# A change to a kernel

A Trainium2 kernel in raw Bass. Each change is traced through the code before it is run; then its result is given, and at the end why.

## The inputs

The reference program's inputs, by name, type and shape:

~~~text
L0_attn_a_x: float32 [8, 512, 256]
L0_attn_a_Wq: float32 [256, 1024]
L0_attn_a_Wk: float32 [256, 2048]
L0_attn_a_Wv: float32 [256, 2048]
L0_attn_a_Wb: float32 [256, 16]
L0_attn_a_Wa: float32 [256, 8]
L0_attn_a_A_log: float32 [8]
L0_attn_a_dt_bias: float32 [8]
L0_attn_a_conv_q_w: float32 [1024, 1, 4]
L0_attn_a_conv_k_w: float32 [2048, 1, 4]
L0_attn_a_conv_v_w: float32 [2048, 1, 4]
L0_attn_a_Wg: float32 [256, 1024]
L0_attn_a_norm_w: float32 [128]
L0_attn_a_Wo: float32 [1024, 256]
L0_attn_b_Wq: float32 [256, 2048]
L0_attn_b_Wk: float32 [256, 512]
L0_attn_b_Wv: float32 [256, 512]
L0_attn_b_Wg: float32 [2048, 4]
L0_attn_b_Wd: float32 [512, 4]
L0_attn_b_Wo: float32 [2048, 256]
L0_ffn_W1: float32 [512, 256]
L0_ffn_b1: float32 [512]
L0_ffn_W2: float32 [512, 512]
L0_ffn_b2: float32 [512]
L0_ffn_W3: float32 [256, 512]
L0_ffn_b3: float32 [256]
~~~

## The kernel

This version passes the check below. Parts that the changes do not touch are left out, as marked.

~~~python
from contextlib import ExitStack
import numpy as np
import concourse.bass as bass
from concourse import mybir
ACT = mybir.ActivationFunctionType
ALU = mybir.AluOpType
F32 = mybir.dt.float32
F32R = mybir.dt.float32r
AX_X = mybir.AxisListType.X
P = 128
B, L, D = 8, 512, 256
KD = D // P
TT = L // P
H = 8
NJ = 2
C = 64
# ... lines 17 to 23 left out
HKV, G = 4, 4
UNREACHED = 1.0e28
NLEV = 7
# ... lines 27 to 66 left out
        self.eng, self.sem, self.n, self.base = eng, sem, 0, 0
# ... lines 68 to 77 left out
def build_tables(nc, io, sems):
    BH = B * H
    with ExitStack() as ctx:
        def sb(name, shape, dtype=F32):
            return ctx.enter_context(nc.sbuf_tensor(name, shape, dtype))
# ... lines 83 to 87 left out
        heads = sb("t_heads", [C, 2 * H])
        x = sb("t_x", [P, TT, D])
        xn = sb("t_xn", [P, TT, D])
# ... lines 91 to 260 left out
NB = 6
def delta_rule(nc, io, sems):
    with ExitStack() as ctx:
        def sb(name, shape, dtype=F32):
            return ctx.enter_context(nc.sbuf_tensor(name, shape, dtype))
# ... lines 266 to 275 left out
        x_hi, x_lo = (sb(f"g_x_{i}", [P, KD, L], F32R) for i in ("hi", "lo"))
        w_hi, w_lo = (two(f"g_w_{i}", [P, KD, NB, P], F32R) for i in ("hi", "lo"))
# ... lines 278 to 296 left out
        U = two("g_U", [P, NC, P])
# ... lines 298 to 306 left out
        at = two("g_at", [P, NC, C])
# ... lines 308 to 317 left out
        on = sb("g_on", [P, TT, P])
        oT = sb("g_oT", [P, L])
# ... lines 320 to 345 left out
        def _(sp):
            sp.dma_start(const[:], io["consts"]).then_inc(s["d_const"], 16)
            sp.dma_start(norm_w[:], io["norm_w"]).then_inc(s["d_const"], 16)
            def store(u):
                sp.wait_ge(s["d_oT"], u + 1)
                sp.dma_start(io["oT_d"][bass.ds(u, 1)].rearrange("a p l -> p (a l)"), oT[:]).then_inc(s["d_store"], 16)
            def weights(h, par):
                for i, piece in enumerate((w_hi, w_lo)):
                    sp.dma_start(piece[par][:].rearrange("p k n c -> p (k n) c").bitcast(F32),
                                 io["ws_d"][bass.ds(h, 1), i:i + 1].rearrange("a i p n c -> p (a i n) c")).then_inc(s[f"d_w{par}"], 16)
                sp.dma_start(taps[par][:], io["taps"][bass.ds(h, 1)].rearrange("a p n t -> p (a n) t")).then_inc(s[f"d_w{par}"], 16)
# ... lines 357 to 368 left out
            with sp.Fori(0, B) as b:
                sp.wait_ge(s["d_xsplit"], 2 * b + 1)
                sp.dma_start(xT[:], io["xT_d"][bass.ds(b, 1)].rearrange("a p k l -> p (a k) l")).then_inc(s["d_xT"], 16)
# ... lines 372 to 379 left out
        def _(pe):
            M = nc.tensor
# ... lines 382 to 390 left out
            def transposes(bank, src, n, sem):
                dst = by_chunk(bank)
                for c in range(n):
                    mm = M.transpose(dst[:, c, :], src(c), ident)
                mm.then_inc(sem, 1)
# ... lines 396 to 415 left out
            def lev_un(u, l, hf):
                pe.wait_ge(s["d_nus"], NL2 * u + 2 * l + hf + 1)
                for c in range(HC):
                    rows = C if l == NLEV - 1 and c else P
                    mm = M.matmul(lev[hf][0:rows, c, 0:C], T[0:rows, hf * HC + c, 0:rows], nu[0:rows, hf * HC + c, :], start=True, stop=True)
                mm.then_inc(s["d_un"], 1)
            def lev_T(u, o, l, hf):
                pe.wait_ge(s["d_U"], NL2 * u + 1 + 2 * l + hf + 1)
                for c in range(HC):
                    rows = C if l == NLEV - 2 and c else P
                    mm = M.transpose(lev[hf][0:rows, c, 0:rows], U[o][0:rows, hf * HC + c, 0:rows], ident[0:rows, 0:rows])
                mm.then_inc(s["d_T"], 1)
            def chain_ks(u, par, c):
                pe.wait_ge(s["d_S"], (NC - 1) * u + c)
                M.matmul(chn[:, 0, :], knT[par][:, c, :], S[c % 2][:], start=True, stop=True).then_inc(s["d_ks"], 1)
            def chain_u(u, par, c):
# ... lines 432 to 436 left out
                M.matmul(chn[:, 1, :], U[par][:, c, :], bv[par][:, 0, :] if c == 0 else R[:], start=True, stop=True).then_inc(s["d_u"], 1)
            def chain_s(u, par, c, made):
# ... lines 439 to 444 left out
                if c < NC - 1:
                    M.matmul(chn[:, 2, :], kend[par][:, c, :], us[:], start=True, stop=True).then_inc(s["d_ds"], 1)
                dst = ob[(c % 2) * C:(c % 2 + 1) * C, c // 2, :]
# ... lines 448 to 457 left out
            def turn(u, par, pair, b, own=True, inverse=True):
                o = 1 - par
                made = u + 1 if inverse else u
                rows = lambda x: x[:].rearrange("p (c t) j -> p c (t j)", c=NC)
# ... lines 462 to 475 left out
                if own:
                    pe.wait_ge(s["d_gm"], u + 1)
                    pe.wait_ge(s["d_L"], 2 * u + 2)
                    M.matmul(dm_b[:], rep[:, 1, :], gsum[:, 1], start=True, stop=True).then_inc(s["d_dm"], 1)
# ... lines 480 to 482 left out
                if own:
                    M.matmul(dmt_b[:], rep[:, 2, :], gsum[:, 0], start=True, stop=True).then_inc(s["d_dm"], 1)
                for l in range(1, 5):
# ... lines 486 to 497 left out
                    if own and l == 1:
                        pe.wait_ge(s["d_exp"], 3 * u + 1)
                        M.matmul(gam_b[:], rep[:, 0, :], gsum[:, 0], start=True, stop=True).then_inc(s["d_dm"], 1)
# ... lines 501 to 552 left out
                if own:
                    pe.wait_ge(s["d_qsq"], u + 1)
                    pe.wait_ge(s["d_knT"], 2 * u + 2)
                    dst = by_chunk(kq_b, C)
# ... lines 557 to 559 left out
                    for hf in (0, 1):
                        dst = by_chunk(gram_b[hf])
# ... lines 562 to 575 left out
        def _(act):
            A = nc.scalar.activation
            def silu(u, n):
                act.wait_ge(s["d_conv"], 5 * u + 1 + n + 1)
                dst = {K0: kT[:, :, 0], K1: kT[:, :, 1], V0: vT[:, :, 0], V1: vT[:, :, 1], QB: qT[:]}[n]
                if n == QB:
                    act.wait_ge(s["d_qg"], u + 1)
                A(dst, conv[n % 2][:], ACT.Silu).then_inc(s["d_silu"], 1)
            def first_tap(u, par, n):
                act.wait_ge(s["d_silu"], 5 * u + max(n, 1))
                act.wait_ge(s["d_proj"], NB * u + 1 + n + 1)
                A(conv[n % 2][:], BANK[n][:], ACT.Copy, scale=taps[par][:, n, CONV - 1:CONV]).then_inc(s["d_tap"], 1)
            def copy_u(u, c):
                act.wait_ge(s["d_u"], NC * u + c + 1)
                A(us[:], chn[:, 1, :], ACT.Copy).then_inc(s["d_us"], 1)
            def copy_T(u, l, hf):
                act.wait_ge(s["d_T"], NT2 * u + 2 * l + hf + 1)
                if l == 0:
                    A(half(T, hf), lev[hf][:], ACT.Copy).then_inc(s["d_Tc"], 1)
                elif l == NLEV - 2:
                    A(half(T, hf)[0:C, :, 0:C], lev[hf][0:C, :, 0:C], ACT.Copy).then_inc(s["d_Tc"], 1)
                else:
                    A(blk(half(T, hf), l, 0), blk(lev[hf][:], l, 0), ACT.Copy).then_inc(s["d_Tc"], 1)
            def turn(u, par, pair=None, own=True, inverse=True):
# ... lines 600 to 605 left out
                if own:
                    act.wait_ge(s["d_dm"], 3 * u + 1)
                    A(dm[:].rearrange("p c n -> p (c n)"), dm_b[:], ACT.Exp).then_inc(s["d_exp"], 1)
                if inverse:
                    copy_T(u, 0, 1)
                if own:
                    act.wait_ge(s["d_dm"], 3 * u + 2)
                    A(dmt[:].rearrange("p c n -> p (c n)"), dmt_b[:], ACT.Exp).then_inc(s["d_exp"], 1)
                    first_tap(u, par, K1)
                for l in range(1, 5):
# ... lines 616 to 619 left out
                    if own and l == 1:
                        act.wait_ge(s["d_dm"], 3 * u + 3)
                        act.wait_ge(s["d_qg"], u + 1)
                        A(gam[:], gam_b[:], ACT.Exp).then_inc(s["d_exp"], 1)
# ... lines 624 to 643 left out
                A(osq[:], ob[:], ACT.Square).then_inc(s["d_osq"], 1)
                if own:
                    silu(u, QB)
                    act.wait_ge(s["d_kss"], u + 1)
                    A(ssd[:], ss[:], ACT.Sqrt).then_inc(s["d_ksd"], 1)
                    act.wait_ge(s["d_qtr"], u + 1)
                    A(sqq[:].rearrange("p m n -> p (m n)"), qtr_b[:], ACT.Square).then_inc(s["d_qsq"], 1)
                for hf in (0, 1):
                    if inverse:
                        copy_T(u, 5, hf)
                    if own:
                        act.wait_ge(s["d_kntr"], 2 * u + 1 + hf)
                        A(half(knT[par], hf), by_chunk(kntr_b[hf]), ACT.Copy).then_inc(s["d_knT"], 1)
                act.wait_ge(s["d_oden"], u + 1)
                A(osd[:], oden[:], ACT.Sqrt).then_inc(s["d_osd"], 1)
                if own:
                    act.wait_ge(s["d_proj"], NB * u + 1 + NB)
                    act.wait_ge(s["d_oT"], u + 2)
                    A(gate[par][:], BANK[GB][:], ACT.Silu).then_inc(s["d_gate"], 1)
# ... lines 663 to 670 left out
        def _(dve):
# ... lines 672 to 675 left out
            def convolve(u, par, n, first, last):
                y, x = conv[n % 2], BANK[n]
                for k in range(first, last):
# ... lines 679 to 681 left out
                    else:
                        dve.wait_ge(ch.sem, ch.base + conv_link[0])
# ... lines 684 to 695 left out
            def lev_add(u, o, l, hf):
                dst = blk(half(U[o], hf), l, 1)
                if l == 0:
# ... lines 699 to 701 left out
                    V.tensor_tensor(dst, dst, packed(half(nu, hf), l), ALU.add).then_inc(s["d_U"], 1)
                else:
                    dve.wait_ge(s["d_un"], NT2 * u + 2 * (l - 1) + hf + 1)
                    rows = C if l == NLEV - 1 else P
                    V.tensor_tensor(dst[0:rows], dst[0:rows], packed(lev[hf][:, :, 0:C], l)[0:rows], ALU.add).then_inc(s["d_U"], 1)
            def chain_R(u, par, c):
                dve.wait_ge(s["d_ks"], (NC - 1) * u + c)
                V.scalar_tensor_tensor(out=R[:], in0=chn[:, 0, :], scalar=ctab[par][:, 0, c:c + 1], in1=bv[par][:, c, :],
                                       op0=ALU.mult, op1=ALU.add).then_inc(s["d_R"], 1)
            def chain_S(u, par, c):
# ... lines 712 to 714 left out
                else:
                    ins = V.scalar_tensor_tensor(out=S[(c + 1) % 2][:], in0=S[c % 2][:], scalar=ctab[par][:, 1, c:c + 1], in1=chn[:, 2, :],
                                                 op0=ALU.mult, op1=ALU.add)
                ins.then_inc(s["d_S"], 1)
            def finish_a(u, par):
                dve.wait_ge(s["d_osq"], u + 1)
                ch.link(V.tensor_reduce(oss[:], osq[:], AX_X, ALU.add))
                V.scalar_tensor_tensor(out=oden[:], in0=oss[:], scalar=1.0 / P, in1=qden[par][:], op0=ALU.mult, op1=ALU.add).then_inc(s["d_oden"], 1)
# ... lines 723 to 726 left out
            def finish_c(u, par):
                dve.wait_ge(s["d_ot"], u + 1)
                dve.wait_ge(s["d_store"], 16 * u + 17)
                V.scalar_tensor_tensor(out=oT[:], in0=chn[:].rearrange("p m n -> p (m n)"), scalar=norm_w[:], in1=gate[par][:],
                                       op0=ALU.mult, op1=ALU.mult).then_inc(s["d_oT"], 1)
            def turn(u, par, pair=None, own=True, inverse=True, base=None):
                ch.turn(u * PER if base is None else base)
                o = 1 - par
                if own:
# ... lines 736 to 738 left out
                    ch.link(V.tensor_tensor(g_parts[C:P, :], g_low[par][C:P, :], g_parts[C:P, :], ALU.subtract))
# ... lines 740 to 801 left out
                if own:
                    dve.wait_ge(s["d_qsq"], u + 1)
                    ch.link(V.tensor_reduce(ssq[:], sqq[:], AX_X, ALU.add))
# ... lines 805 to 809 left out
                if own:
                    dve.wait_ge(s["d_kq"], u + 1)
                    dve.wait_ge(s["d_dp"], 2 * u + 2)
                    V.tensor_tensor(at[par][:], by_chunk(kq_b, C), dmt[:], ALU.mult).then_inc(s["d_at"], 1)
# ... lines 814 to 819 left out
            for t in (oT, knT[0], kend[0], bv[0], U[0], knT[1], kend[1], bv[1]):
# ... lines 821 to 825 left out
            with dve.Fori(0, B) as b:
# ... lines 827 to 832 left out
        def _(pool):
            G = nc.gpsimd
            def split_x(b):
# ... lines 836 to 839 left out
                G.tensor_tensor(flat(x_hi), flat(xT), one, ALU.mult).then_inc(s["d_xsplit"], 1)
                pool.wait_ge(s["d_xsplit"], 2 * b + 2)
                G.tensor_tensor(flat(x_lo), flat(xT), flat(x_hi), ALU.subtract).then_inc(s["d_xsplit"], 1)
# ... lines 843 to 862 left out
            for t in (U[1], Lm, T, at[0], at[1], qg[0], qg[1], gate[0], gate[1], ctab[0], ctab[1]):
# ... lines 864 to 874 left out
            with pool.Fori(0, B) as b:
# ... lines 876 to 880 left out
          "d_proj", "d_tap", "d_rep", "d_xsplit", "d_gm0", "d_gm", "d_dm", "d_exp", "d_conv", "d_silu", "d_gate", "d_ktr", "d_ksq", "d_kss", "d_ksd",
          "d_kn", "d_kntr", "d_knT", "d_qtr", "d_qsq", "d_vtr", "d_bv", "d_kq", "d_at", "d_gram", "d_L", "d_init", "d_dp",
          "d_kend", "d_qg", "d_nu", "d_nus", "d_un", "d_U", "d_T", "d_Tc",
          "d_ks", "d_R", "d_u", "d_us", "d_ds", "d_S", "d_o", "d_osq", "d_oden", "d_osd", "d_on", "d_ot", "d_oT", "d_dve"]
def feed_forward(nc, io, sems, p, src, dst, delta_out):
    with ExitStack() as ctx:
        def sb(name, shape, dtype=F32):
            return ctx.enter_context(nc.sbuf_tensor(f"{p}_{name}", shape, dtype))
        def ps(name, shape):
            return ctx.enter_context(nc.psum_tensor(f"{p}_{name}", shape, F32))
        def parts(name, shape):
            return tuple(sb(f"{name}_{i}", shape, F32R) for i in ("hi", "lo"))
        s = {n: sems[f"{p}_{n}"] for n in FFN_SEMS}
# ... lines 894 to 906 stand in the diff
        stats, mv, rstd, eps = sb("stats", [P, TT, 6]), sb("mv", [P, TT, 2]), sb("rstd", [P, TT]), sb("eps", [P, 1])
        mark, start = sb("mark", [P, 1]), sb("start", [P, 1])
# ... lines 909 to 922 stand in the diff
            with eng.Fori(0, (B - 4) // 2) as bp:
                for par in (1, 0):
                    body(bp * 2 + 2 - par, par, False, 2)
            body(B - 3, 1, False, 2)
            body(B - 2, 0, False, 1)
            body(B - 1, 1, False, 0)
        block = ctx.enter_context(nc.Block())
        @block.sync
# ... lines 931 to 938 stand in the diff
            def rows_of(name):
# ... lines 940 to 968 stand in the diff
            store(B - 1, 1)
            sp.wait_ge(s["out"], 16 * B)
        @block.tensor
        def _(pe):
            M = nc.tensor
            def product(out, terms):
                n = 0
                for hi, lo, moving_hi, moving_lo in terms:
                    for a, c in ((hi, moving_hi), (lo, moving_hi), (hi, moving_lo)):
# ... lines 978 to 990 stand in the diff
                pe.wait_ge(s["xn"], b + 1)
                for k in range(KD):
                    for m in range(TT):
                        mm = M.transpose(xps[k][:, m * P:(m + 1) * P], xn[:, m, k * P:(k + 1) * P], ident[:])
                    mm.then_inc(s["tr"], 1)
            def layer_one(b, first):
                pe.wait_ge(s["x_hi"], KD * b + KD)
                pe.wait_ge(s["x_lo"], KD * b + KD)
                for n in range(N1):
                    if not first:
                        pe.wait_ge(s["h2v" if n % 2 else "h2a"], 2 * b - 2 + n // 2 + 1)
                    at = slice(n * P, (n + 1) * P)
                    product(hid[n][:], [(w1[0][:, k, at], w1[1][:, k, at], x_hi[:, k, :], x_lo[:, k, :]) for k in range(KD)]).then_inc(s["l1"], 1)
            def layer_two(n):
# ... lines 1005 to 1016 stand in the diff
                if first:
# ... lines 1018 to 1036 stand in the diff
            layer_three(B - 1)
        @block.scalar
        def _(act):
            A = nc.scalar.activation
            def norm(b):
                act.wait_ge(s["mv"], b + 1)
                A(rstd[:], mv[:, :, 1], ACT.Sqrt, bias=eps[:]).then_inc(s["std"], 1)
            def columns(b):
# ... lines 1045 to 1104 stand in the diff
            V = nc.vector
            ch = Chain(dve, s["dve"])
            ADD = 2 if delta_out else 0
            PER = TT + 1 + TT + ADD
            def norm(b, par):
                ch.turn(b * PER)
                dve.wait_ge(s[f"x{par}"], 8 * b - 8 * par + 16)
                for i in range(ADD):
                    dve.wait_ge(s["wo"], 2 * b + 1 + i)
                    t = x[par][:, 2 * i:2 * i + 2, :]
                    ch.link(V.tensor_tensor(t, t, wide[i][:], ALU.add))
                V.memset(mark[:], 0.0).then_inc(s["xin"], 1)
                for m in range(TT):
# ... lines 1118 to 1120 left out
                    ins = V.bn_aggr(mv[:, m, :], stats[:, m, :])
                ins.then_inc(s["mv"], 1)
                dve.wait_ge(s["std"], b + 1)
                ch.link(V.reciprocal(rstd[:], rstd[:]))
                for m in range(TT):
                    ch.link(V.tensor_scalar(xn[:, m, :], x[par][:, m, :], mv[:, m, 0:1], rstd[:, m:m + 1], ALU.subtract, ALU.mult))
                V.memset(mark[:], 0.0).then_inc(s["xn"], 1)
                assert ch.n == PER
            def columns(b):
                for k in range(KD):
                    dve.wait_ge(s["x_hi"], KD * b + k + 1)
                    V.tensor_tensor(x_lo[:, k, :], xps[k][:], x_hi[:, k, :], ALU.subtract).then_inc(s["x_lo"], 1)
            def relu(b, n, bias, done, free, first, sem):
# ... lines 1134 to 1140 stand in the diff
            def result(b, par):
                dve.wait_ge(s["xb"], b + 1)
                for i in (0, 1):
                    dve.wait_ge(s["l3"], 2 * b + 1 + i)
                    t = xb[par][:, 2 * i:2 * i + 2, :]
                    V.tensor_tensor(t, t, wide[i][:], ALU.add).then_inc(s["y"], 1)
# ... lines 1147 to 1175 stand in the diff
        @block.gpsimd
        def _(pool):
# ... lines 1178 to 1187 stand in the diff
            def keep(b, par, first):
                pool.wait_ge(s["xin"], b + 1)
                if not first:
                    pool.wait_ge(s["out"], 16 * b - 16)
                G.tensor_tensor(xb[par][:], x[par][:], b3[:].unsqueeze(1).to_broadcast([P, TT, D]), ALU.add).then_inc(s["xb"], 1)
            def turn(b, par, first, more):
                for n in range(N1):
# ... lines 1195 to 1221 stand in the diff
        def sb(name, shape):
            return ctx.enter_context(nc.sbuf_tensor(f"a_{name}", shape, F32))
        def ps(name, shape):
            return ctx.enter_context(nc.psum_tensor(f"a_{name}", shape, F32))
        s = {n: sems[f"a_{n}"] for n in ATTN_SEMS}
        const = sb("const", [P, NCONST])
        cc = {k: const[:, lo:hi] for k, (lo, hi) in CONSTS.items()}
        ident = cc["ident"]
        NQ, NK = HKV * G, HKV
        GW = G * P + 2 * P
        SCALE = float(P) ** -0.5
        TAIL = TT - 1
        wqT, wvT = sb("wqT", [P, NQ, D]), sb("wvT", [P, NK, D])
# ... lines 1235 to 1237 left out
        wo = sb("wo", [P, G, D])
        xin, x, xn = sb("xin", [P, TT, D]), sb("x", [P, TT, D]), sb("xn", [P, TT, D])
# ... lines 1240 to 1244 left out
        bias = sb("bias", [P, TT, L])
# ... lines 1246 to 1248 left out
        low = [sb(f"low{i}", [P, TT]) for i in (0, 1)]
# ... lines 1250 to 1253 left out
        oT = sb("oT", [P, G, L])
# ... lines 1255 to 1261 left out
        first = [0, L, 2 * L - P, 3 * L - 3 * P]
        block = ctx.enter_context(nc.Block())
        def loop(eng, turn, before=None, after=None):
# ... lines 1265 to 1272 left out
            with eng.Fori(0, B - 1) as b:
                batch(b, False)
            batch(B - 1, True)
        @block.sync
        def _(sp):
            rows = lambda ap: ap.rearrange("a (m p) d -> p (a m) d", p=P)
            def load_x(b):
                sp.dma_start(xin[:], rows(io[src][bass.ds(b, 1)])).then_inc(s["xin"], 16)
            def load_w(n):
                sp.dma_start(w[:], io["w_groups"][bass.ds(n, 1)].rearrange("a p k n -> p (a k) n")).then_inc(s["w"], 16)
            def load_wo(n):
                sp.dma_start(wo[:], io["wo_b"][bass.ds(n * G * P, G * P)].rearrange("(g p) d -> p g d", p=P)).then_inc(s["wo"], 16)
# ... lines 1285 to 1291 left out
            def before(b, last):
                if not last:
                    sp.wait_ge(s["xn"], b + 1)
# ... lines 1295 to 1302 left out
            def after(b, last):
                sp.wait_ge(s["xadd"], 2 * HKV * b + 2 * HKV + 1)
                sp.dma_start(rows(io[dst][bass.ds(b, 1)]), x[:]).then_inc(s["out"], 16)
            loop(sp, turn, before, after)
            sp.wait_ge(s["out"], 16 * B + 1)
            sp.wait_ge(s["w"], 16 * B * HKV + 16)
            sp.wait_ge(s["wo"], 16 * B * HKV + 16)
        @block.tensor
        def _(pe):
            M = nc.tensor
            def pro_transposes(b):
                pe.wait_ge(s["xn"], b + 1)
                for k, bank in ((0, pa), (1, pb)):
                    for m in range(TT):
                        mm = M.transpose(bank[:, m * P:(m + 1) * P], xn[:, m, k * P:(k + 1) * P], ident)
                    mm.then_inc(s["tr"], 1)
            def pro_rows(b):
                pe.wait_ge(s["xTa"], b + 1)
                pe.wait_ge(s["xTv"], b + 1)
                for bank, wt in ((pa, wqg), (pb, wvd)):
                    for k in range(KD):
                        mm = M.matmul(bank[0:HKV, :], wt[:, k, :], xT[:, k, :], start=(k == 0), stop=(k == KD - 1))
                mm.then_inc(s["rows"], 1)
            def pro_spread(b, half):
# ... lines 1327 to 1331 left out
                for bank, n in ((pa, 2 * half), (pb, 2 * half + 1)):
                    M.matmul(bank[:], cc["pick_group"][0:HKV, n * P:(n + 1) * P], krow[:], start=True, stop=True).then_inc(s["spread"], 1)
            def query(t, g):
# ... lines 1335 to 1338 left out
                for k in range(KD):
                    mm = M.matmul(qbank(g)[:], w[:, k, g * P:(g + 1) * P], xT[:, k, :], start=(k == 0), stop=(k == KD - 1))
                mm.then_inc(s["q"], 1)
            def scores(t, g):
                pe.wait_ge(s["qT"], G * t + g + 1)
                for i in range(TT):
                    j = g * TT + i
                    pe.wait_ge(s["lg"], G * TT * t + max(j, 1))
                    M.matmul(sc[i % 2][:, 0:width(i)], qT[g % 2][:, i * P:(i + 1) * P], kT[:, 0:width(i)], start=True, stop=True).then_inc(s["sc"], 1)
            def flag_rows(t):
                pe.wait_ge(s["fl"], t + 1)
                pe.wait_ge(s["vt"], t + 1)
                for i in range(TAIL):
                    mm = M.transpose(pb[0:TAIL, i * P:(i + 1) * P], fl[:, i, :], ident)
                mm.then_inc(s["ftr"], 1)
            def turn_probs(t, g):
                pe.wait_ge(s["nrm"], G * t + g + 1)
                for k in range(TT):
                    bank, at = place[k]
                    for i in range(k, TT):
                        mm = M.transpose(tp[bank][:, at + (i - k) * P:at + (i - k + 1) * P], pr[g % 2][:, i, k * P:(k + 1) * P], ident)
                    if k != 2:
                        mm.then_inc(s["ptr"], 1)
            def values(t, g):
                pe.wait_ge(s["pta"], 2 * G * t + 2 * g + 2)
                pe.wait_ge(s["ptv"], G * t + g + 1)
                pe.wait_ge(s["oT"], G * t + g + 1)
                for k in range(TT):
                    M.matmul(out[:, k * P:L], v[:, k, :], pt[:, first[k]:first[k] + L - k * P], start=(k == 0), stop=False)
                if g == 0:
                    pe.wait_ge(s["frow"], t + 1)
                M.matmul(out[:, 0:TAIL * P], vtail[:], frow[:], start=False, stop=True).then_inc(s["pv"], 1)
            def turn(b, n, t, nxt):
                pe.wait_ge(s["w"], 16 * t + 16)
                pe.wait_ge(s["xadd"], 2 * t + 1)
                for k in range(KD):
                    mm = M.matmul(pa[:], w[:, k, G * P:(G + 1) * P], xT[:, k, :], start=(k == 0), stop=(k == KD - 1))
# ... lines 1376 to 1381 left out
                for m in range(TT):
                    for k in range(KD):
                        mm = M.matmul(pb[:, m * P:(m + 1) * P], xT[:, k, m * P:(m + 1) * P], w[:, k, (G + 1) * P:GW], start=(k == 0), stop=(k == KD - 1))
# ... lines 1385 to 1387 left out
                for m in range(1, TT):
                    mm = M.matmul(pb[0:TAIL, 0:P], cc["tails"][:, m * TAIL:(m + 1) * TAIL], v[:, m, :], start=(m == 1), stop=(m == TT - 1))
# ... lines 1390 to 1411 left out
                pe.wait_ge(s["wo"], 16 * t + 16)
                pe.wait_ge(s["oT"], G * t + G + 1)
                for bank, ms in ((pa, (0, 1)), (pb, (2, 3))):
                    for j, m in enumerate(ms):
                        for g in range(G):
                            mm = M.matmul(bank[:, j * D:(j + 1) * D], oT[:, g, m * P:(m + 1) * P], wo[:, g, :], start=(g == 0), stop=(g == G - 1))
# ... lines 1418 to 1433 left out
        def _(act):
            A = nc.scalar.activation
            def pro_std(b):
                act.wait_ge(s["mv"], b + 1)
                A(rstd[:], mv[:, :, 1], ACT.Sqrt, bias=eps[:]).then_inc(s["std"], 1)
            def pro_columns(b):
                act.wait_ge(s["tr"], 2 * b + 1)
                A(xT[:, 0, :], pa[:], ACT.Copy).then_inc(s["xTa"], 1)
            def pro_gate(b):
                act.wait_ge(s["gc"], b + 1)
                A(sig[:], sig[:], ACT.Exp, scale=-1.0).then_inc(s["sig"], 1)
            def pro_keep(b):
                for half in (0, 1):
                    act.wait_ge(s["spread"], 4 * b + 2 * half + 1)
                    A(kb[:, 2 * half, :], pa[:], ACT.Copy).then_inc(s["kba"], 1)
# ... lines 1449 to 1453 left out
            def evac(t, g):
                act.wait_ge(s["ptr"], 3 * G * t + 3 * g + 2)
                A(pt[:, first[1]:first[2]], tp[1][:, 0:L - P], ACT.Copy).then_inc(s["pta"], 1)
                act.wait_ge(s["ptr"], 3 * G * t + 3 * g + 3)
                A(pt[:, first[2]:first[2] + 3 * P], tp[2][:, 0:3 * P], ACT.Copy).then_inc(s["pta"], 1)
            def head_out(t, g):
                act.wait_ge(s["pv"], G * t + g + 1)
                A(oT[:, g, :], out[:], ACT.Copy).then_inc(s["oT"], 1)
            def turn(b, n, t, nxt):
# ... lines 1463 to 1465 left out
                A(v[:], pb[:].rearrange("p (m d) -> p m d", m=TT), ACT.Copy).then_inc(s["v"], 1)
                evac(t, 0)
                act.wait_ge(s["vtp"], t + 1)
                A(vtail[:], pb[0:TAIL, 0:P], ACT.Copy).then_inc(s["vt"], 1)
# ... lines 1470 to 1495 left out
        def _(dve):
# ... lines 1497 to 1500 left out
            def pro_norm(b):
# ... lines 1502 to 1513 left out
                V.memset(mark[:, G * TT + 1:G * TT + 2], 0.0).then_inc(s["xn"], 1)
            def pro_columns(b):
                dve.wait_ge(s["tr"], 2 * b + 2)
                V.tensor_copy(xT[:, 1, :], pb[:]).then_inc(s["xTv"], 1)
            def pro_bias(b):
                pch.turn(b * PRO, 2 * TT + 1)
                dve.wait_ge(s["rows"], b + 1)
# ... lines 1521 to 1527 left out
                V.scalar_tensor_tensor(out=krow[:], in0=brow[:], scalar=1.0 / SCALE, in1=pen[:], op0=ALU.mult, op1=ALU.add).then_inc(s["krow"], 1)
# ... lines 1529 to 1535 left out
            def logits(t, g):
                for i in range(TT):
                    dve.wait_ge(s["sc"], G * TT * t + g * TT + i + 1)
                    V.memset(mark[:, g * TT + i:g * TT + i + 1], 0.0)
                    V.tensor_tensor_reduce(pr[g % 2][:, i, 0:width(i)], sc[i % 2][:, 0:width(i)], bias[:, i, 0:width(i)],
                                           -SCALE, 3.0e38, ALU.add, ALU.min, low[g % 2][:, i:i + 1]).then_inc(s["lg"], 1)
# ... lines 1542 to 1553 left out
            def turn(b, n, t, nxt):
# ... lines 1555 to 1591 left out
                for i, bank in enumerate((pa, pb)):
                    dve.wait_ge(s["y"], 2 * t + 1 + i)
                    xi = x[:, 2 * i:2 * i + 2, :]
                    V.tensor_tensor(xi, xi, bank[:].rearrange("p (m d) -> p m d", m=2), ALU.add).then_inc(s["xadd"], 1)
# ... lines 1596 to 1609 left out
        def _(pool):
# ... lines 1611 to 1617 left out
            def before(b, last):
                pool.wait_ge(s["xin"], 16 * b + 16)
                pool.wait_ge(s["out"], 16 * b + 1)
                Gp.tensor_tensor(x[:], xin[:], start[:, 0:1].unsqueeze(2).to_broadcast([P, TT, D]), ALU.add).then_inc(s["xc"], 1)
# ... lines 1622 to 1633 left out
STAGES = [
    (T_SEMS, build_tables),
    (D_SEMS, delta_rule),
    ([f"f_{n}" for n in FFN_SEMS], lambda nc, io, sems: feed_forward(nc, io, sems, "f", "x", "x1_d", True)),
    ([f"a_{n}" for n in ATTN_SEMS], lambda nc, io, sems: attention(nc, io, sems, "x1_d", "x2_d")),
    ([f"h_{n}" for n in FFN_SEMS], lambda nc, io, sems: feed_forward(nc, io, sems, "h", "x2_d", "out", False)),
]
def build(nc, io):
    for names, stage in STAGES:
        with ExitStack() as ctx:
            sems = {n: ctx.enter_context(nc.semaphore(n)) for n in names}
            stage(nc, io, sems)
            if stage is not STAGES[-1][1]:
                with nc.Block() as block:
                    @block.sync
                    def _(sp):
                        for sem in sems.values():
                            sp.sem_clear(sem)
def kernel(**inputs):
# ... lines 1653 to 1658 left out
    def heads(w):
        n = w.shape[1] // (H * P)
        return w.reshape(KD, P, n, H, P).transpose(3, 1, 0, 2, 4)
# ... lines 1662 to 1684 left out
    io = {k: nc.dram_tensor(k, v.shape, mybir.dt.from_np(v.dtype), kind="ExternalInput").ap() for k, v in arrays.items()}
    io["xT_d"] = nc.dram_tensor("xT_d", (B, P, KD, L), F32).ap()
    io["ws_d"] = nc.dram_tensor("ws_d", (H + 1, 2, P, KD * NB, P), F32).ap()
    io["tab_d"] = nc.dram_tensor("tab_d", (B, H, P, 5 * NC), F32).ap()
    io["oT_d"] = nc.dram_tensor("oT_d", (B * H + 3, P, L), F32).ap()
    io["x1_d"] = nc.dram_tensor("x1_d", (B, L, D), F32).ap()
    io["x2_d"] = nc.dram_tensor("x2_d", (B, L, D), F32).ap()
    io["out"] = nc.dram_tensor("out", (B, L, D), F32, kind="ExternalOutput").ap()
# ... lines 1693 to 1695 left out
~~~

## The check

Each version is built for the chip and then run in the instruction-level simulator with its race detector on. The run must end, and the outputs must be finite and agree with the reference within bounds. A version can fail by a data race, a semaphore race, a deadlock, NaN or inf, wrong values, a read of memory that it has not written, or a refusal by the build. The simulator fills memory that was never written with NaN and refuses most reads of bytes that still belong to an earlier tile.

## Change 1, to the kernel above

~~~diff
--- before.py
+++ after.py
@@ -894,13 +894,11 @@
         ident = sb("ident", [P, P])
         F1, F2 = io["w1T"].shape[1], io["w2T"].shape[1]
         N1, N2 = F1 // P, F2 // P
-        raw_a = sb("raw_a", [P, max(N1 * F2, H * D)])
-        raw_1, raw_3 = sb("raw_1", [P, KD * F1]), sb("raw_3", [P, N2 * D])
-        w1, w2, w3 = parts("w1", [P, KD, F1]), parts("w2", [P, N1, F2]), parts("w3", [P, N2, D])
+        raw_1, raw_2 = sb("raw_1", [P, KD * F1]), sb("raw_2", [P, N1 * F2])
+        w1, w2, w3 = parts("w1", [P, KD, F1]), parts("w2", [P, N1, F2]), sb("w3", [P, N2, D])
         b1, b2, b3 = sb("b1", [P, N1]), sb("b2", [P, N2]), sb("b3", [P, D])
-        wo = parts("wo", [P, H, D]) if delta_out else None
-        oT = sb("oT", [P, H, L]) if delta_out else None
-        o_hi, o_lo = parts("o", [P, H, L]) if delta_out else (None, None)
+        wo = sb("wo", [P, H, D]) if delta_out else None
+        oT = [sb(f"oT{i}", [P, H, L]) for i in (0, 1)] if delta_out else None
         x = [sb(f"x{i}", [P, TT, D]) for i in (0, 1)]
         xb = [sb(f"xb{i}", [P, TT, D]) for i in (0, 1)]
         xn = sb("xn", [P, TT, D])
@@ -909,14 +907,14 @@
         x_hi, x_lo = parts("xT", [P, KD, L])
         hs = sb("hs", [P, N1, L])
         h1_hi, h1_lo = parts("h1", [P, N1, L])
-        h2_hi, h2_lo = parts("h2", [P, N2, L])
+        h2 = sb("h2", [P, N2, L])
         wide = [ps(f"wide{i}", [P, 2, D]) for i in (0, 1)]
         xps = [ps(f"xps{i}", [P, L]) for i in (0, 1)]
         hid = [ps(f"hid{i}", [P, L]) for i in range(4)]
         rows = lambda ap: ap.rearrange("a (m p) d -> p (a m) d", p=P)
         flat = lambda t: t[:].rearrange("p k n -> p (k n)")
         assert N1 == N2 == 4
-        weights = ([(wo, raw_a, "wo_in")] if delta_out else []) + [(w1, raw_1, "w1_in"), (w2, raw_a, "w2_in"), (w3, raw_3, "w3_in")]
+        weights = [(w1, raw_1, "w1_in"), (w2, raw_2, "w2_in")]
         READY = {name: i + 1 for i, (_, _, name) in enumerate(weights)}
         def turns(eng, body):
             body(0, 0, True, 2)
@@ -931,8 +929,8 @@
         def _(sp):
             def load(b, par):
                 sp.dma_start(x[par][:], rows(io[src][bass.ds(b, 1)])).then_inc(s[f"x{par}"], 16)
-            def load_heads(b):
-                sp.dma_start(oT[:], io["oT_d"][bass.ds(b * H + 3, H)].rearrange("h p l -> p h l")).then_inc(s["oT"], 16)
+            def load_heads(b, par):
+                sp.dma_start(oT[par][:], io["oT_d"][bass.ds(b * H + 3, H)].rearrange("h p l -> p h l")).then_inc(s[f"oT{par}"], 16)
             def store(b, par):
                 sp.wait_ge(s["y"], 2 * b + 3)
                 sp.dma_start(rows(io[dst][bass.ds(b, 1)]), xb[par][:]).then_inc(s["out"], 16)
@@ -940,29 +938,26 @@
                 return io[name].rearrange("(k p) n -> p k n", p=P)
             load(0, 0)
             if delta_out:
-                sp.dma_start(raw_a[:, 0:H * D].rearrange("p (h d) -> p h d", h=H), rows_of("wo_a")).then_inc(s["wo_in"], 16)
-                load_heads(0)
+                sp.dma_start(wo[:], rows_of("wo_a")).then_inc(s["wo_in"], 16)
+                load_heads(0, 0)
             sp.dma_start(ident[:], io["consts"][:, CONSTS["ident"][0]:CONSTS["ident"][1]]).then_inc(s["id"], 16)
             sp.dma_start(raw_1[:].rearrange("p (k n) -> p k n", k=KD), rows_of("w1T")).then_inc(s["w1_in"], 16)
             sp.dma_start(b1[:], io["b1"]).then_inc(s["bias"], 16)
             sp.dma_start(b2[:], io["b2"]).then_inc(s["bias"], 16)
             sp.dma_start(b3[:], io["b3"].partition_broadcast(P)).then_inc(s["bias"], 16)
             load(1, 1)
-            sp.dma_start(raw_3[:].rearrange("p (k n) -> p k n", k=N2), rows_of("w3T")).then_inc(s["w3_in"], 16)
+            sp.dma_start(raw_2[:].rearrange("p (k n) -> p k n", k=N1), rows_of("w2T")).then_inc(s["w2_in"], 16)
+            sp.dma_start(w3[:], rows_of("w3T")).then_inc(s["w3_in"], 16)
             if delta_out:
-                sp.wait_ge(s["w_lo"], READY["wo_in"])
-            sp.dma_start(raw_a[:, 0:N1 * F2].rearrange("p (k n) -> p k n", k=N1), rows_of("w2T")).then_inc(s["w2_in"], 16)
-            if delta_out:
-                sp.wait_ge(s["o_lo"], H)
-                load_heads(1)
+                load_heads(1, 1)
             def turn(b, par, first, more):
                 if more == 2:
                     sp.wait_ge(s["xb"], b + 1)
                     sp.wait_ge(s["xn"], b + 1)
                     load(b + 2, par)
                     if delta_out:
-                        sp.wait_ge(s["o_lo"], H * b + 2 * H)
-                        load_heads(b + 2)
+                        sp.wait_ge(s["wo"], 2 * b + 2)
+                        load_heads(b + 2, par)
                 if not first:
                     store(b - 1, 1 - par)
             turns(sp, turn)
@@ -978,13 +973,17 @@
                         mm = M.matmul(out, a, c, start=(n == 0), stop=(n == 3 * len(terms) - 1))
                         n += 1
                 return mm
-            def project_out(b, first):
-                pe.wait_ge(s["o_lo"], H * b + H)
+            def single(out, terms):
+                for i, (a, c) in enumerate(terms):
+                    mm = M.matmul(out, a, c, start=(i == 0), stop=(i == len(terms) - 1))
+                return mm
+            def project_out(b, par, first):
+                pe.wait_ge(s[f"oT{par}"], 8 * b - 8 * par + 16)
                 for m in range(TT):
                     if not first and m % 2 == 0:
                         pe.wait_ge(s["y"], 2 * b - 2 + m // 2)
                     at = slice(m * P, (m + 1) * P)
-                    mm = product(wide[m // 2][:, m % 2, :], [(o_hi[:, h, at], o_lo[:, h, at], wo[0][:, h, :], wo[1][:, h, :]) for h in range(H)])
+                    mm = single(wide[m // 2][:, m % 2, :], [(oT[par][:, h, at], wo[:, h, :]) for h in range(H)])
                     if m % 2:
                         mm.then_inc(s["wo"], 1)
             def turn_rows(b):
@@ -1005,12 +1004,13 @@
                 at = slice(n * P, (n + 1) * P)
                 product(hid[n][:], [(w2[0][:, k, at], w2[1][:, k, at], h1_hi[:, k, :], h1_lo[:, k, :]) for k in range(N1)]).then_inc(s["l2"], 1)
             def layer_three(b):
-                pe.wait_ge(s["h2_lo"], N2 * b + N2)
+                pe.wait_ge(s["h2a"], 2 * b + 2)
+                pe.wait_ge(s["h2v"], 2 * b + 2)
                 if not delta_out:
                     pe.wait_ge(s["y"], 2 * b + 1)
                 for m in range(TT):
                     at = slice(m * P, (m + 1) * P)
-                    mm = product(wide[m // 2][:, m % 2, :], [(h2_hi[:, k, at], h2_lo[:, k, at], w3[0][:, k, :], w3[1][:, k, :]) for k in range(N2)])
+                    mm = single(wide[m // 2][:, m % 2, :], [(h2[:, k, at], w3[:, k, :]) for k in range(N2)])
                     if m % 2:
                         mm.then_inc(s["l3"], 1)
             def turn(b, par, first, more):
@@ -1018,19 +1018,20 @@
                     pe.wait_ge(s["w_lo"], READY["w1_in"])
                 layer_one(b, first)
                 if first:
-                    pe.wait_ge(s["w_lo"], READY["w3_in"])
+                    pe.wait_ge(s["w_lo"], READY["w2_in"])
+                    pe.wait_ge(s["w3_in"], 16)
                 else:
                     layer_three(b - 1)
                 if more and delta_out:
-                    project_out(b + 1, first)
+                    project_out(b + 1, 1 - par, first)
                 pe.wait_ge(s["h1_lo"], N1 * b + N1)
                 for n in range(N2):
                     if more and n == N2 - 1:
                         turn_rows(b + 1)
                     layer_two(n)
             if delta_out:
-                pe.wait_ge(s["w_lo"], READY["wo_in"])
-                project_out(0, True)
+                pe.wait_ge(s["wo_in"], 16)
+                project_out(0, 0, True)
             pe.wait_ge(s["id"], 16)
             turn_rows(0)
             turns(pe, turn)
@@ -1045,60 +1046,34 @@
                 for k in range(KD):
                     act.wait_ge(s["tr"], KD * b + k + 1)
                     A(x_hi[:, k, :], xps[k][:], ACT.Copy).then_inc(s["x_hi"], 1)
-            def heads(b, hs_):
-                for h in hs_:
-                    A(o_hi[:, h, :], oT[:, h, :], ACT.Copy).then_inc(s["o_hi"], 1)
             def relu(b, n, bias, done, free, first, sem):
                 act.wait_ge(s[done], 4 * b + n + 1)
                 if not first:
                     act.wait_ge(s[free[0]], 4 * b + free[1] + n + 1)
-                A(hs[:, n, :], hid[n][:], ACT.Relu, bias=bias[:, n:n + 1]).then_inc(s[sem], 1)
+                A((h2 if done == "l2" else hs)[:, n, :], hid[n][:], ACT.Relu, bias=bias[:, n:n + 1]).then_inc(s[sem], 1)
             def high(b, n, hi, have, sem):
                 act.wait_ge(s[have], 2 * b + n // 2 + 1)
                 A(hi[:, n, :], hs[:, n, :], ACT.Copy).then_inc(s[sem], 1)
             def turn(b, par, first, more):
                 for n in (0, 2):
-                    relu(b, n, b1, "l1", ("h2_lo", -4), first, "h1a")
+                    relu(b, n, b1, "l1", ("h1_lo", -4), first, "h1a")
                     high(b, n + 1, h1_hi, "h1v", "h1ah")
-                split = delta_out and more == 2
-                if split:
-                    act.wait_ge(s["oT"], 16 * b + 48)
-                    act.wait_ge(s["wo"], 2 * b + 4)
-                    heads(b + 2, (0, 1))
                 if more:
                     norm(b + 1)
-                relu(b, 0, b2, "l2", ("h1_lo", 0), False, "h2a")
-                if split:
-                    heads(b + 2, (2, 3))
-                high(b, 1, h2_hi, "h2v", "h2ah")
-                if split:
-                    heads(b + 2, (4, 5))
-                relu(b, 2, b2, "l2", ("h1_lo", 0), False, "h2a")
-                if split:
-                    heads(b + 2, (6, 7))
+                relu(b, 0, b2, "l2", None, True, "h2a")
+                relu(b, 2, b2, "l2", None, True, "h2a")
                 if more:
                     columns(b + 1)
-                high(b, 3, h2_hi, "h2v", "h2ah")
             act.wait_ge(s["eps"], 1)
             def split(i):
                 pair, raw, name = weights[i]
                 act.wait_ge(s[name], 16)
                 A(flat(pair[0]), raw[:, 0:pair[0].shape[1] * pair[0].shape[2]], ACT.Copy).then_inc(s["w_hi"], 1)
             split(0)
-            if delta_out:
-                act.wait_ge(s["oT"], 16)
-                heads(0, range(H))
-                split(1)
             norm(0)
             columns(0)
-            for i in range(2 if delta_out else 1, len(weights)):
-                split(i)
+            split(1)
             act.wait_ge(s["bias"], 48)
-            if delta_out:
-                act.wait_ge(s["oT"], 32)
-                act.wait_ge(s["wo"], 2)
-                act.wait_ge(s["o_lo"], H)
-                heads(1, range(H))
             turns(act, turn)
         @block.vector
         def _(dve):
@@ -1134,7 +1109,7 @@
                 dve.wait_ge(s[done], 4 * b + n + 1)
                 if not first:
                     dve.wait_ge(s[free[0]], 4 * b + free[1] + n + 1)
-                V.tensor_scalar(hs[:, n, :], hid[n][:], bias[:, n:n + 1], 0.0, ALU.add, ALU.max).then_inc(s[sem], 1)
+                V.tensor_scalar((h2 if done == "l2" else hs)[:, n, :], hid[n][:], bias[:, n:n + 1], 0.0, ALU.add, ALU.max).then_inc(s[sem], 1)
             def high(b, n, hi, have, sem):
                 dve.wait_ge(s[have], 2 * b + n // 2 + 1)
                 V.tensor_copy(hi[:, n, :], hs[:, n, :]).then_inc(s[sem], 1)
@@ -1147,29 +1122,24 @@
             def turn(b, par, first, more):
                 for n in (0, 2):
                     high(b, n, h1_hi, "h1a", "h1vh")
-                    relu(b, n + 1, b1, "l1", ("h2_lo", -4), first, "h1v")
+                    relu(b, n + 1, b1, "l1", ("h1_lo", -4), first, "h1v")
                 if not first:
                     result(b - 1, 1 - par)
                 if more:
                     norm(b + 1, 1 - par)
-                high(b, 0, h2_hi, "h2a", "h2vh")
-                relu(b, 1, b2, "l2", ("h1_lo", 0), False, "h2v")
-                high(b, 2, h2_hi, "h2a", "h2vh")
+                relu(b, 1, b2, "l2", None, True, "h2v")
                 if more:
                     columns(b + 1)
-                relu(b, 3, b2, "l2", ("h1_lo", 0), False, "h2v")
+                relu(b, 3, b2, "l2", None, True, "h2v")
             def split(i):
                 pair, raw, _ = weights[i]
                 dve.wait_ge(s["w_hi"], i + 1)
                 V.tensor_tensor(flat(pair[1]), raw[:, 0:pair[0].shape[1] * pair[0].shape[2]], flat(pair[0]), ALU.subtract).then_inc(s["w_lo"], 1)
             dve.wait_ge(s["eps"], 1)
             split(0)
-            if delta_out:
-                split(1)
             norm(0, 0)
             columns(0)
-            for i in range(2 if delta_out else 1, len(weights)):
-                split(i)
+            split(1)
             dve.wait_ge(s["bias"], 48)
             turns(dve, turn)
             result(B - 1, 1)
@@ -1178,10 +1148,6 @@
             G = nc.gpsimd
             G.memset(eps[:], LN_EPS).then_inc(s["eps"], 1)
             G.memset(start[:], 0.0).then_inc(s["y"], 1)
-            def heads(b, hs_):
-                for h in hs_:
-                    pool.wait_ge(s["o_hi"], H * b + h + 1)
-                    G.tensor_tensor(o_lo[:, h, :], oT[:, h, :], o_hi[:, h, :], ALU.subtract).then_inc(s["o_lo"], 1)
             def low(b, n, hi, lo, have, sem):
                 pool.wait_ge(s[have[n % 2]], 2 * b + n // 2 + 1)
                 G.tensor_tensor(lo[:, n, :], hs[:, n, :], hi[:, n, :], ALU.subtract).then_inc(s[sem], 1)
@@ -1195,27 +1161,11 @@
                     low(b, n, h1_hi, h1_lo, ("h1vh", "h1ah"), "h1_lo")
                 if more:
                     keep(b + 1, 1 - par, first)
-                split = delta_out and more == 2
-                second = lambda n: low(b, n, h2_hi, h2_lo, ("h2vh", "h2ah"), "h2_lo")
-                if split:
-                    heads(b + 2, (0, 1, 2, 3))
-                second(0)
-                if split:
-                    heads(b + 2, (4, 5))
-                second(1)
-                if split:
-                    heads(b + 2, (6, 7))
-                second(2)
-                second(3)
-            if delta_out:
-                heads(0, range(H))
             pool.wait_ge(s["bias"], 48)
             keep(0, 0, True)
-            if delta_out:
-                heads(1, range(H))
             turns(pool, turn)
-FFN_SEMS = ["x0", "x1", "oT", "id", "bias", "wo_in", "w1_in", "w2_in", "w3_in", "w_hi", "w_lo", "o_hi", "o_lo", "y", "out", "wo", "xn", "tr",
-            "x_hi", "x_lo", "l1", "l2", "l3", "h1a", "h1v", "h1ah", "h1vh", "h1_lo", "h2a", "h2v", "h2ah", "h2vh", "h2_lo",
+FFN_SEMS = ["x0", "x1", "oT0", "oT1", "id", "bias", "wo_in", "w1_in", "w2_in", "w3_in", "w_hi", "w_lo", "y", "out", "wo", "xn", "tr",
+            "x_hi", "x_lo", "l1", "l2", "l3", "h1a", "h1v", "h1ah", "h1vh", "h1_lo", "h2a", "h2v",
             "mv", "std", "xin", "xb", "eps", "dve"]
 def attention(nc, io, sems, src, dst):
     with ExitStack() as ctx:
~~~

### Trace

1. The diff, in order.
 - Buffers: `raw_a` and `raw_3` go, `raw_2` appears. `w3`, `wo` and `h2` become single F32 tiles, `oT` becomes a pair, and `o_hi`/`o_lo` go. `weights` keeps w1 and w2.
 - SP: `load_heads(b, par)` uses `oT0`/`oT1`. `wo` and `w3` are loaded directly, `w2T` goes to `raw_2`, and the waits on `w_lo` and `o_lo` go. The turn waits on `wo` 2b+2.
 - PE: `single` replaces `product` in `project_out` and `layer_three`, with new waits on `oT{par}`, `h2a`/`h2v`, `w3_in` and `wo_in`.
 - ACT and DVE: second-layer `relu` writes `h2` without a free wait, first-layer `relu` waits on `h1_lo` instead of `h2_lo`, and the second `high` goes.
 - Pool: `heads` and the second `low` go.
 - `FFN_SEMS`: six names out, two in.

2. Space and operands. With H*D = 2048 and F2 = 512, old sizes per partition were raw_a 8, raw_3 4, w3 8, wo 16, oT 16, o 32 and h2 16 KiB, 100 in all. New ones are raw_2 8, w3 4, wo 8, oT 32 and h2 8, 60 in all. Space shrinks. The new matmuls take F32 on both sides from SBUF, 128 stationary columns and 256 moving, into a PSUM F32 half bank. Attention's matmuls already use F32 this way.

3. Could two accumulation groups in one bank damage each other? `wide[0]` takes m=0 and then m=1, each with `start=(i == 0)` and run to its end. The Trainium skill's PSUM page says a starting matmul clears bits over the bank, not data. The m=0 group is finished when m=1 clears, so its sum stands.

4. Who fills the direct tiles before use? `sp.dma_start(wo[:], rows_of("wo_a"))` raises `wo_in` to 16, and PE runs `pe.wait_ge(s["wo_in"], 16)` before `project_out(0, 0, True)`. `w3` raises `w3_in`, waited for in PE's first turn, before `layer_three(0)` in turn 1. The stage "h" has `delta_out` false, so `wo` and `oT` are None and every use is guarded.

5. The weight splits. READY is w1_in 1, w2_in 2. ACT runs split(0), norm(0), columns(0), split(1), and DVE runs the same order. PE waits `w_lo` 1 before `layer_one(0)` and 2 before layer two. Does DVE's norm(0) block on something PE holds? It waits `wo` 1 and 2, from `project_out(0)`, which needs only `wo_in` and `oT0`. Both are loaded without a wait, so start-up moves.

6. The `oT` counts. `pe.wait_ge(s[f"oT{par}"], 8 * b - 8 * par + 16)`: b=0 asks 16, b=1 par=1 asks 16, b=2 asks 32, b=3 par=1 asks 32, b=7 asks 64. Loads per parity are b=0,2,4,6 and 1,3,5,7, four times 16. Could two loads share a semaphore in flight? The load of b+2 follows `sp.wait_ge(s["wo"], 2 * b + 2)`, which needs `project_out(b)` finished, and that already waited for the full count of load b. The same wait frees `oT[par]` before it is overwritten. In `project_out(b + 1, 1 - par, first)` the parity agrees with the batch. Closed.

7. Reuse of `hs`, layer one. Batch b writes slice n after `h1_lo` reaches 4b-4+n+1; for b=1, n=0 that is 1, and for b=7, n=3 it is 28. `low(b-1, n)` waited for the `high` of that slice, so both readers of the old slice are done. Layer two no longer writes `hs`, so dropping `free` there removes no needed protection. With `first` True, `free[0]` with None is never evaluated.

8. Reuse of `h1_hi`/`h1_lo`: the old wait on `h2_lo` has gone. Does anything still hold `high(b, ...)` behind `layer_two(b-1)`, which reads every k slice? `high(b, 0)` waits `h1a` 2b+1, from an ACT relu that waited `l1` 4b+1. That matmul follows all of `layer_two(b-1)` on PE. The TensorE page states that MATMULs start and complete in program order. Pool's `low` gets the same through `h1vh`/`h1ah`; moreover DVE's `relu(b-1, 3)` waited for `l2` 4b before its turn b. Closed by the `l1` wait.

9. `h2`. ACT writes n=0,2, DVE n=1,3, each raising `h2a` or `h2v` twice a batch. `layer_three(b)` waits for 2b+2 of both, so all four slices are written. Can `relu(b)` overwrite `h2` while `layer_three(b-1)` reads it? It waits `l2` 4b+n+1, and in turn b PE issues layer one, `layer_three(b-1)`, `project_out(b+1)`, then layer two. In-order matmul completion covers it, also in turn 7 where ACT has no norm between.

10. `hid` banks. `layer_two(n)` waits `h1_lo` 4b+4, reached only after every first-layer relu read its bank. `layer_one(b)` waits `h2a`/`h2v` 2b-2+n//2+1, the second-layer relu of that same bank: for b=1, n=3, `h2v` 2. Nothing depended on the removed `high`.

11. `wide` banks. `layer_three(b)` with delta has no `y` wait; `layer_one(b+1)` waited for `x_lo`, which follows norm(b+1)'s reading of `wide`. `project_out(b+1)` waits `y` 2b and 2b+1, which 1+2b from results 0..b-1 meets. For turn 0 the flag skips it, and layer one there already implies norm(0).

12. Deadlock in a middle turn, b=3. PE: layer one, `layer_three(2)`, `project_out(4)` needing `oT0` 48 (SP turn 2) and `y` 6 and 7 from DVE's `result(2)`, which needs the preceding l3. DVE then does norm(4) with `std` from ACT. ACT reads l2 n=0 and n=2 before columns(4), both issued before `turn_rows(4)`; DVE reads n=1, does columns, then n=3, which PE issues last. Pool: `low`, then `keep(4)` needing `xin` 5 and `out` 48. SP turn 3 waits `xb` 4, `xn` 4 and `wo` 8, all from turn 2, then stores batch 2. Last turn: nothing is prepared, then `layer_three(7)` and `result(7)`. No cycle.

13. Names. Printed users of `oT`, `o_hi`, `o_lo`, `h2ah`, `h2vh` and `h2_lo` are all removed, and `oT0`/`oT1` are in the list. Values: full F32 products replace three split products of the same terms, so no loss is expected.

14. Weighing. No fault was followed to an end. The riskiest new access is the direct write of `h2` by `relu` against `layer_three(b-1)`, closed by `act.wait_ge(s[done], 4 * b + n + 1)` with PE's in-order completion. The forecast is a pass.

Verdict before the run: it passes the check (chance of passing: 92 in 100).

### Result

The version failed with a semaphore race.

~~~text
SemaphoreRace: SP (I-3450) increments semaphore 196:f_out from 80 to 96 and is not ordered after Pool (I-5080)'s wait for it >= 80, which can be met by SP (I-3448) (incremented it to 80) and also by this update: on hardware the wait may pass after either.
~~~

## Trying a fix

The message sets SP's `f_out` increment from 80 to 96 against Pool's wait for 80. Stores add 16 each, so that increment is `store(5)`, issued in SP turn 6, and the wait is `16 * b - 16` in `keep(6)`, in Pool turn 5. SP turns up to 5 wait for `xb` b+1, hence for `keep(b)`, before `store(b - 1)`; turns 6 and 7 have `more` 1 and 0 and skip that wait. Before the change, Pool's second `low` followed `keep(6)` and raised `h2_lo`, which held `layer_three(5)`, `result(5)` and `store(5)`. Dropping it and that wait cut the path; `h1_lo` of batch 5 precedes `keep(6)`. `keep(7)`, waiting for 96, has the same gap against `store(6)`. A repair must order each store after the keep that counts earlier stores. Making SP's `xb` wait unconditional covers both turns and both stages, with no Pool work restored.

~~~diff
--- before.py
+++ after.py
@@ -952,6 +952,6 @@
                 load_heads(1, 1)
             def turn(b, par, first, more):
+                sp.wait_ge(s["xb"], b + 1)
                 if more == 2:
-                    sp.wait_ge(s["xb"], b + 1)
                     sp.wait_ge(s["xn"], b + 1)
                     load(b + 2, par)
~~~

SP turn 6 now waits for `xb` 7, so `store(5)` follows `keep(6)`; turn 7 waits for `xb` 8, so `store(6)` follows `keep(7)`. Neither wait closes a cycle: `keep(6)` needs `out` 80 from turn 5, and `keep(7)` needs 96 from turn 6. Earlier turns keep their order and no space is added. The `x`, `oT` and `y` counts were recounted without finding a gap. The remaining risk is another ordering that Pool's removed work supplied, or a numerical bound. Chance of passing: 90 in 100.

The patched version passed the check.

The run confirms that the one changed wait is enough for the check; a chip was not used. It cures the fault: `store(5)` and `store(6)` now follow `keep(6)` and `keep(7)`, while all of the change stays. The cost is that `store(5)` can no longer start before `keep(6)` is done, nor `store(6)` before `keep(7)`. No other place needs mending; `store(7)` has no later `keep`. The sentence before the run that a repair must order each store after the `keep` asks too much: a wait by SP for the full `out` count of the earlier stores, placed before the next store, would also remove the race.

## Why change 1 failed

The rule is that of a wait for at least a count: an increment that it did not count, but that could meet it in place of one that it counted, must be ordered after the wait, or after the increments that it counted. `store(5)` was ordered after neither: nothing held it behind `keep(6)`, and SP waits for no `out` count between `store(4)` and `store(5)`.

A chip could be harmed (not run). The Trainium skill's DMA page says two DMAs in flight sharing a semaphore can fill a count early; Pool could then overwrite `xb[0]` under store 4.

The trace in hindsight. No step tested `out` for a wait that two stores can meet. Step 12 came closest: it quoted "`keep(4)` needing `xin` 5 and `out` 48", but only for deadlock; store 3, which that wait does not count, comes in turn 4, where SP's `xb` wait gives the order. For the last turn it said "nothing is prepared" and it passed over turn 6, where `more` is 1.

The removed waits on `h2_lo` were examined in steps 7 to 9 only as protection of `hs`, `h1` and `h2`. All three also carried a Pool order towards the stores: PE's in `layer_three`, the `("h2_lo", -4)` wait that DVE's first-layer `relu` passed before `result`, and the same wait in ACT's first-layer `relu`, which DVE's `high` awaited through `h1a` before `result`. Both the removed block and the `if more == 2:` guard, which the patched version moves below the `xb` wait, are printed. Listing what still tied Pool to SP in turn 6 would have shown the gap.

To carry over. When a change drops an engine's later work and the wait on it, check each semaphore that engine waits on. In the tail turns too, every increment that such a wait does not count, but that could meet it in place of one that it counted, must still be ordered after the wait, or after the increments that the wait counted.
